# A change to a kernel

A Trainium2 kernel in Tile for eight cores. Each change is traced through the code before it is run; then its result is given, and at the end why.

## The inputs

From the reference program:

~~~python
kernel_name = 'mk_vit_tower_cls_d1_tok_img1024_r4_2f946e'
~~~

The reference program's inputs, by name, type and shape, before any split over the cores:

~~~text
x: bfloat16 [64, 3, 96, 96]
cls_tok: bfloat16 [1, 1, 256]
L0_tok_W: bfloat16 [768, 256]
L0_tok_b: bfloat16 [256]
L0_attn_norm1_w: bfloat16 [256]
L0_attn_norm1_b: bfloat16 [256]
L0_attn_wq: bfloat16 [256, 256]
L0_attn_bq: bfloat16 [256]
L0_attn_wk: bfloat16 [256, 256]
L0_attn_bk: bfloat16 [256]
L0_attn_wv: bfloat16 [256, 256]
L0_attn_bv: bfloat16 [256]
L0_attn_wg: bfloat16 [256, 256]
L0_attn_bg: bfloat16 [256]
L0_attn_wo: bfloat16 [256, 256]
L0_attn_bo: bfloat16 [256]
L0_attn_gn_w: bfloat16 [256]
L0_attn_gn_b: bfloat16 [256]
L0_attn_norm2_w: bfloat16 [256]
L0_attn_norm2_b: bfloat16 [256]
L0_attn_w_in: bfloat16 [256, 1364]
L0_attn_b_in: bfloat16 [1364]
L0_attn_w_out: bfloat16 [682, 256]
L0_attn_b_out: bfloat16 [256]
L0_ffn_gate_w: bfloat16 [64, 256]
L0_ffn_gate_bias: bfloat16 [64]
L0_ffn_eg_w: bfloat16 [64, 128, 256]
L0_ffn_eu_w: bfloat16 [64, 128, 256]
L0_ffn_ed_w: bfloat16 [64, 256, 128]
L0_ffn_sg_w: bfloat16 [256, 256]
L0_ffn_su_w: bfloat16 [256, 256]
L0_ffn_sd_w: bfloat16 [256, 256]
~~~

## The kernel

This version passes the check below. Parts that the changes do not touch are left out, as marked.

~~~python
import numpy as np
from concourse import bass, mybir
BF, F16, F32 = mybir.dt.bfloat16, mybir.dt.float16, mybir.dt.float32
ACT = mybir.ActivationFunctionType
ALU = mybir.AluOpType
AX = mybir.AxisListType
EPS = 1e-5
TILES = [(0, 111), (112, 111), (224, 74)]
FCH = [(j * 128, min(128, 682 - j * 128)) for j in range(6)]
T = 298
def input_shard_spec():
    ax = ("core_a", "core_b", "hbm")
    return {"x": (ax, None, None, None), "L0_ffn_eg_w": (ax, None, None), "L0_ffn_eu_w": (ax, None, None),
            "L0_ffn_ed_w": (ax, None, None)}
def _consts():
# ... lines 16 to 24 left out
        for ch in range(2):
# ... lines 26 to 31 left out
    par = np.zeros((128, 2), np.float32)
# ... lines 33 to 47 left out
    blob = np.concatenate([raw(ident, bf), raw(ident, np.float16), raw(lists, bf), raw(indp, bf), raw(fl, np.float32)], 1)
    return dict(blob=blob.view(bf), D=D.reshape(128, -1).astype(np.float16))
def kernel(tc, ins, outs):
    nc = tc.nc
    out = outs[0]
    C = {k: nc.inline_tensor(v, name="cst_" + k) for k, v in _consts().items()}
# ... lines 54 to 57 left out
    with ExitStack() as es:
        cp = es.enter_context(tc.tile_pool(name="const", bufs=1))
        sp = es.enter_context(tc.tile_pool(name="work", bufs=1))
        dp = es.enter_context(tc.tile_pool(name="dram", bufs=1, space=bass.MemoryType.DRAM))
        def load(eng, shape, src, name, dt=BF):
            t = cp.tile(shape, dt, name=name)
            eng.dma_start(out=t[:], in_=src)
            return t
        epst = cp.tile([128, 2], F32, name="epst")
        nc.vector.memset(epst[:, 0:1], EPS)
        nc.vector.memset(epst[:, 1:2], EPS * EPS)
        zero = cp.tile([128, 256], BF, name="zero")
        nc.vector.memset(zero[:], 0.0)
# ... lines 71 to 88 stand in the diff
        row = 0
        for k in ["norm1_w", "norm1_b", "bq", "bk", "bg"]:
            nc.gpsimd.dma_start(out=vecs[row:row + 2, 0, :], in_=w[k].rearrange("(a p) -> a p", p=128))
            VI[k] = row
            row += 2
        row = 0
        for k in ["gn_w", "gn_b", "norm2_w", "norm2_b"]:
            nc.gpsimd.dma_start(out=vecs[row:row + 2, 1, :], in_=w[k].rearrange("(a p) -> a p", p=128))
            VI[k] = 32 + row
            row += 2
        for k, off in (("bu", 0), ("bgg", 682)):
            nc.gpsimd.dma_start(out=vecs[row:row + 5, 1, :], in_=w["b_in"][off:off + 640].rearrange("(a p) -> a p", p=128))
            nc.gpsimd.dma_start(out=vecs[row + 5:row + 6, 1, 0:42], in_=w["b_in"][off + 640:off + 682][None, :])
            VI[k] = 32 + row
            row += 6
        rows = cp.tile([1, 3, 256], BF, name="rows")
        W = {}
        for k in ["wq", "wk", "wg", "wv"]:
            W[k] = load(nc.sync, [128, 2, 256], w[k].rearrange("(k p) e -> p k e", p=128), k)
        nc.sync.dma_start(out=rows[:, 0, :], in_=w["bv"][None, :])
        wen = cp.tile([128, 8, 3, 256], BF, name="wen", tag="big")
        for a, b in ((0, 2), (2, 8)):
            nc.sync.dma_start(out=wen[:, a:b, 0, :], in_=w["eg_w"][a:b].rearrange("l i h -> i l h"))
            nc.sync.dma_start(out=wen[:, a:b, 1, :], in_=w["eu_w"][a:b].rearrange("l i h -> i l h"))
            nc.sync.dma_start(out=wen[:, a:b, 2, :], in_=w["ed_w"][a:b].rearrange("l (p k) i -> p l (k i)", k=2))
        Dm = load(nc.sync, [128, 4, 444], C["D"][:, :].rearrange("p (r f) -> p r f", r=4), "Dm", F16)
        W["wo"] = load(nc.sync, [128, 2, 256], w["wo"].rearrange("(k p) e -> p k e", p=128), "wo")
        nc.sync.dma_start(out=rows[:, 1, :], in_=w["bo"][None, :])
        w_in = load(nc.sync, [128, 2, 1364], w["w_in"].rearrange("(k p) e -> p k e", p=128), "w_in")
        w_out = cp.tile([128, 6, 256], BF, name="w_out")
        nc.sync.dma_start(out=w_out[:, 0:5, :], in_=w["w_out"][0:640, :].rearrange("(k p) e -> p k e", p=128))
        nc.sync.dma_start(out=w_out[0:42, 5, :], in_=w["w_out"][640:682, :])
        nc.sync.dma_start(out=rows[:, 2, :], in_=w["b_out"][None, :])
        gw = load(nc.sync, [64, 256], w["gate_w"][:, :], "gw")
        gbias = cp.tile([128, 64], BF, name="gbias")
        nc.sync.dma_start(out=gbias[:], in_=w["gate_bias"][None, :].broadcast_to([128, 64]))
        wsn = cp.tile([128, 2, 3, 256], BF, name="wsn")
        nc.sync.dma_start(out=wsn[:, :, 0, :], in_=w["sg_w"].rearrange("(c p) h -> p c h", p=128))
        nc.sync.dma_start(out=wsn[:, :, 1, :], in_=w["su_w"].rearrange("(c p) h -> p c h", p=128))
        for c in range(2):
            nc.sync.dma_start(out=wsn[:, c, 2, :].rearrange("p (k i) -> p k i", k=2),
                              in_=w["sd_w"][:, c * 128:c * 128 + 128].rearrange("(p k) i -> p k i", k=2))
        pinned = cp.tile([1, 1], F32, name="pinned")
        onesr = cp.tile([1, 128], BF, name="onesr")
# ... lines 133 to 139 stand in the diff
                tc.tile_pool(name="wk", bufs=2) as wk:
            def padded(name, width=T):
                t = sp.tile([128, 2, width], F16, name=name)
                nc.gpsimd.memset(t[:, :, 111:112], 0.0)
                nc.gpsimd.memset(t[:, :, 223:224], 0.0)
                return t
            pT = sp.tile([128, 6, 8, 37], BF, name="pT")
            nc.vector.memset(pT[:, :, :, 0:1], 0.0)
            xnT, x2T, xT = padded("xnT"), padded("x2T"), padded("xT", 352)
            nc.gpsimd.memset(xT[:, :, T:352], 0.0)
            sTp = [cp.tile([128, 4, 462], F16, name="sT0"), sp.tile([128, 4, 462], F16, name="sT1")]
            for t in sTp:
                nc.gpsimd.memset(t[:, :, 444:462], 0.0)
            comb = sp.tile([128, 3, 64], F16, name="comb")
            nc.gpsimd.memset(comb[:], 0.0)
            onec = cp.tile([128, 1], F16, name="onec")
            nc.gpsimd.memset(onec[:], 1.0)
            lst = sp.tile([1, 72], I32, name="lst")
            nc.gpsimd.memset(lst[:], 0)
            wsT = sp.tile([128, 2, 6, 128], BF, name="wsT")
            weT = sp.tile([128, 8, 6, 128], BF, name="weT")
            wall = dp.tile([8, 8, 128, 768], BF, name="wall")
            mvs = [sp.tile([128, 3, 2], F32, name=f"mv{i}") for i in range(2)]
            for t in mvs:
                nc.vector.memset(t[:], 1.0)
            vec = [None, None]
            def rsqrt(dst, src, tmp):
                nc.vector.tensor_scalar(dst.bitcast(I32), src.bitcast(I32), -0.5, float(0x5F3759DF), op0=ALU.mult, op1=ALU.add)
                for _ in range(2):
                    nc.vector.scalar_tensor_tensor(tmp, dst, -0.5, dst, op0=ALU.mult, op1=ALU.mult)
                    nc.vector.tensor_tensor(tmp, tmp, src, op=ALU.mult)
                    nc.vector.scalar_tensor_tensor(dst, tmp, 1.5, dst, op0=ALU.add, op1=ALU.mult)
            def prep(src, dst, tag, e1, e2):
                wp = (psS if tag[0] == "S" else ps).tile([128, 6, 128], BF, tag=tag, name="wp")
                sv = src.rearrange("p a f -> p (a f)")
                for b in range(6):
                    nc.tensor.transpose(wp[:, b, :], sv[:, b * 128:b * 128 + 128], identb[:])
                e1(dst[:, 0:4], wp[:, 0:4])
                e2(dst[:, 4:6].rearrange("p a f -> p (a f)").rearrange("p (h k) -> p k h", k=2), wp[:, 4:6])
            ac, vc = nc.scalar.copy, nc.vector.tensor_copy
            es2 = es.enter_context(ExitStack())
            cc = es2.enter_context(tc.collective(replica_groups=[list(range(8))], shared_outs=[wall[:]], sems=1))
            (recv,) = cc.sems
# ... lines 183 to 196 stand in the diff
                vec[a] = cp.tile([128, 32], F32, name=f"vec{a}")
# ... lines 198 to 205 stand in the diff
            h = [sp.tile([128, 256], F32, name=f"h{i}") for i in range(3)]
            x0 = [sp.tile([128, 256], F32, name=f"x0{i}") for i in range(3)]
            def patch(c):
                vc(xr[:, c], xs[:, c].rearrange("p py (gw px) -> p gw py px", px=16))
                pp = ps.tile([128, 6, 96], BF, tag="A", name="pA")
                for g in range(6):
                    nc.tensor.transpose(pp[:, g, :], xr[:, c, g].rearrange("p py px -> p (py px)"), identb[0:96, 0:96])
# ... lines 213 to 313 stand in the diff
            def scores(i):
                t0, n = TILES[i]
                for r in range(4):
                    s = psS.tile([128, 4, 111], F32, tag=f"S{r}", name="sps")
                    for ch in range(2):
                        for j in range(2):
                            nc.tensor.matmul(s[:n, ch * 2 + j, :n], kT[j][r * 32:r * 32 + 32, ch, t0:t0 + n],
                                             qT[r * 32:r * 32 + 32, ch, t0:t0 + n], start=True, stop=True)
                    sps[i, r] = s
            def mask(i, r):
                n = TILES[i][1]
                q3 = lambda a: a.rearrange("p (a q) -> p a q", a=4)[:, :, :n]
                src = sps[i, r][:n, :, :n]
                if r % 2:
                    raw = wk.tile([128, 444], F16, tag="raw")
                    ac(q3(raw[:n]), src)
                    src = q3(raw[:n])
                nc.vector.tensor_tensor(q3(sTp[i % 2][:n, r, 0:444]), src, q3(Dm[:n, r, :]), op=ALU.mult)
            def av(i):
                n = TILES[i][1]
                rp = rps[i] = ps.tile([128, 256], F32, tag="B", name="pB")
                for hd in range(16):
                    ch, r, j = hd // 8, (hd % 8) // 2, hd % 2
                    c0 = (ch * 2 + j) * 111
                    nc.tensor.matmul(rp[:, hd * 16:hd * 16 + 16], sTp[i % 2][:n, r, c0:c0 + 128], vs[i][:n, hd * 16:hd * 16 + 16],
                                     start=True, stop=True)
                sq = sqs[i] = wk.tile([128, 256], F32, tag="sq", name="sq")
                nc.scalar.activation(sq[:n], rp[:n], ACT.Square, scale=0.25)
            def red(i):
                n = TILES[i][1]
                var = vars_[i] = wk.tile([128, 16], F32, tag="var", name="var")
                nc.vector.tensor_reduce(var[:n], sqs[i][:n].rearrange("p (h d) -> p h d", d=16), AX.X, ALU.add)
                nc.scalar.activation(var[:n], var[:n], ACT.Sqrt, bias=epst[:n, 0:1])
            def gnm(i):
                n = TILES[i][1]
                var = vars_[i]
                nc.vector.reciprocal(var[:n], var[:n])
                gn = gns[i] = wk.tile([128, 256], F16, tag="z", name="gn")
                nc.vector.tensor_tensor(gn[:n].rearrange("p (h d) -> p h d", d=16), rps[i][:n].rearrange("p (h d) -> p h d", d=16),
                                        var[:n].unsqueeze(2).broadcast_to([n, 16, 16]), op=ALU.mult)
                tps[i] = tr2(gn, n)
# ... lines 355 to 361 stand in the diff
                    nc.tensor.matmul(ap_[:n], gateb[:, ch, t0:t0 + n], W["wo"][:, ch, :], start=False, stop=False)
                for ch in range(2):
                    nc.tensor.matmul(ap_[:n], mT[:, ch, :n], W["wo"][:, ch, :], start=False, stop=ch == 1)
            def ln2a(i):
                n = TILES[i][1]
                x1 = x1s[i] = wk.tile([128, 256], F32, tag="x1", name="x1")
                nc.vector.tensor_tensor(x1[:n], aps[i][:n], x0[i][:n], op=ALU.add)
                rr[i] = sp.tile([128, 256], F32, name=f"r1{i}")
                nc.gpsimd.tensor_tensor(rr[i][:n], x1[:n], h[i][:n], op=ALU.add)
                hi[i] = sp.tile([128, 256], F16, name=f"hi{i}")
                lo[i] = sp.tile([128, 256], F16, name=f"lo{i}")
                nc.gpsimd.tensor_copy(hi[i][:n], rr[i][:n])
                nc.gpsimd.tensor_tensor(lo[i][:n], rr[i][:n], hi[i][:n], op=ALU.subtract)
                st = wk.tile([128, 6], F32, tag="st")
                mv = wk.tile([128, 2], F32, tag="mv")
                rs = wk.tile([128, 1], F32, tag="rs")
                nc.vector.bn_stats(st[:n], x1[:n])
                nc.vector.bn_aggr(mv[:n], st[:n])
                nc.scalar.activation(rs[:n], mv[:n, 1:2], ACT.Sqrt, bias=epst[:n, 0:1])
                if i == 2:
                    pin(ACT.Silu, rs[0:1, 0:1])
                return mv, rs
# ... lines 384 to 398 stand in the diff
            mask(1, 1)
            red(0)
            mask(1, 2)
            gnm(0)
# ... lines 403 to 408 stand in the diff
            red(1)
            mask(2, 1)
# ... lines 411 to 442 stand in the diff
                gp = ps.tile([128, T], F32, tag="B", name="pB")
                for k in range(2):
                    nc.tensor.matmul(up[:fn], w_in[:, k, f0:f0 + fn], x2T[:, k, :], start=k == 0, stop=k == 1)
                for k in range(2):
                    nc.tensor.matmul(gp[:fn], w_in[:, k, 682 + f0:682 + f0 + fn], x2T[:, k, :], start=k == 0, stop=k == 1)
                s = wk.tile([128, T], F16, tag="s")
                nc.scalar.activation(s[:fn], up[:fn], ACT.Silu, bias=V("bu", j)[:fn])
                f = wk.tile([128, T], F16, tag="f")
                nc.vector.scalar_tensor_tensor(f[:fn], gp[:fn], V("bgg", j)[:fn], s[:fn], op0=ALU.add, op1=ALU.mult)
                if j > 0:
                    ffn_down(j - 1, fl)
                if j == 1:
                    gps = psS.tile([128, 2, 64], BF, tag="S3", name="gps")
# ... lines 456 to 495 stand in the diff
                for k in range(2):
                    nc.tensor.matmul(gp[:], wg(k), xT[:, k, 0:T], start=k == 0, stop=k == 1)
                for k in range(2):
                    nc.tensor.matmul(up[:], wg(2 + k), xT[:, k, 0:T], start=k == 0, stop=k == 1)
                s = wk.tile([128, T], F16, tag="s", name="s")
                nc.scalar.activation(s[:], gp[:], ACT.Silu)
                return s, up
            def down(m, wd, last=False):
                for i, (t0, n) in enumerate(TILES):
                    nc.tensor.matmul(yp[i][:n], m[:, t0:t0 + n], wd, start=False, stop=last, skip_group_check=True)
            sc = sp.tile([128, 3, 64], F32, name="sc")
            nc.scalar.activation(sc[:], lp[:], ACT.Tanh, scale=0.5)
            sh = gu(lambda b: wsT[:, 0, b, :])
            nc.vector.scalar_tensor_tensor(sc[:], sc[:], 0.5, gb32[:].unsqueeze(1).broadcast_to([128, 3, 64]), op0=ALU.mult, op1=ALU.add)
            gs = sp.tile([128, 3, 8], F32, name="gs")
            s4 = sc[:].rearrange("p t (g e) -> p (t g) e", e=8)
            nc.vector.tensor_reduce(gs[:].rearrange("p t g -> p (t g)"), s4, AX.X, ALU.max)
            m8 = sp.tile([128, 3, 8], F32, name="m8")
            for i in range(3):
                nc.vector.max(m8[:, i], gs[:, i])
            nc.vector.tensor_tensor(gs[:], gs[:], m8[:, :, 3:4].broadcast_to([128, 3, 8]), op=ALU.is_ge)
            nc.vector.tensor_tensor(s4, s4, gs[:].rearrange("p t g -> p (t g)").unsqueeze(2).broadcast_to([128, 24, 8]), op=ALU.mult)
            t8 = sp.tile([128, 3, 8], F32, name="t8")
# ... lines 519 to 552 stand in the diff
            vc(lst[:, 4:68], lp_[:])
            vc(lst[:, 0:1], t4[0:1, 1:2])
# ... lines 555 to 561 stand in the diff
                if c:
                    s, up = gu(lambda b: wsT[:, 1, b, :])
                m = wk.tile([128, T], F16, tag="ms", name="ms")
                nc.vector.tensor_tensor(m[:], up[:], s[:], op=ALU.mult)
                ms.append(m)
            for c in range(2):
# ... lines 568 to 575 stand in the diff
            SP = [ENG.SP]
            total = nc.values_load(lst[0:1, 0:1], min_val=1, max_val=64, skip_runtime_bounds_check_because=why)
            def chunk(c, ids):
                if c % 2 == 0:
                    _, ids = nc.values_load_multi_w_load_instructions(lst[0:1, 4 + 2 * c:8 + 2 * c], engines=SP, min_val=0, max_val=63,
# ... lines 581 to 591 stand in the diff
                return ids
            def nest(c, ids):
                ids = chunk(c, ids)
                def end():
                    for k in (2 * c, 2 * c + 1):
                        down(mm[k % 4], wsl[k % NS][:, 512:768], last=k % 2 == 1)
                if c == 31:
# ... lines 599 to 606 left out
            for i, (t0, n) in enumerate(TILES):
                (ac if i == 1 else vc)(fin[i][:n], yp[i][:n])
            es2.close()
        every = [cp.tile([128, 8, 256], BF, name=f"every{i}") for i in range(3)]
        ov = out.rearrange("(r i) n d -> (i n) r d", r=8)
        with tc.collective(replica_groups=[list(range(8))], shared_outs=[e[:] for e in every], sems=3) as c2:
            for i, (t0, n) in enumerate(TILES):
                c2.remote_dma_broadcast_einops(every[i][:n], fin[i][:n], remote_sem=c2.sems[i], repeat="R p f -> S p R f")
            for i, (t0, n) in enumerate(TILES):
                c2.wait_inc(c2.sems[i], 16, acquire=[every[i][:n]])
        for i, (t0, n) in enumerate(TILES):
            (nc.sync, nc.scalar, nc.sync)[i].dma_start(out=ov[i * 111:i * 111 + n], in_=every[i][:n])
~~~

## The check

Each version is built for the chip and then run in the instruction-level simulator with its race detector on. The run must end, and the outputs must be finite and agree with the reference within bounds. A version can fail by a data race, a semaphore race, a deadlock, NaN or inf, wrong values, a read of memory that it has not written, or a refusal by the build. The simulator fills memory that was never written with NaN and refuses most reads of bytes that still belong to an earlier tile. Tile gives a tile its slot at its first write; tiles of one tag take their slots in the order in which the code first writes them, while other ready work may be reordered; a deadlock over slots is found when the kernel is built.

## Change 1, to the kernel above

~~~diff
--- before.py
+++ after.py
@@ -71,18 +71,19 @@
         xs = cp.tile([96, 3, 8, 96], BF, name="xs", tag="xs")
         xv = w["x"].rearrange("b c (g py) w -> c b g (py w)", py=8)
         blob = cp.tile([128, 634], BF, name="blob")
-        nc.scalar.dma_start(out=blob[:, 0:634], in_=C["blob"][:, :])
         tokw = cp.tile([128, 6, 256], BF, name="tokw")
         tv = w["tok_W"].rearrange("(k p) e -> p k e", p=128)
         for c in range(3):
             nc.sync.dma_start(out=xs[:, c].rearrange("p py w -> p (py w)"), in_=xv[c])
+            if c == 0:
+                nc.sync.dma_start(out=blob[:, 0:634], in_=C["blob"][:, :])
         nc.sync.dma_start(out=tokw[:], in_=tv)
         identb, identh = blob[:, 0:128], blob[:, 128:256].bitcast(F16)
         lists, ind = blob[0:64, 256:386], blob[0:2, 386:498]
         iot, par = blob[0:64, 498:628].bitcast(F32), blob[:, 628:632].bitcast(F32)
         clsb = cp.tile([2, 256], BF, name="clsb")
-        nc.scalar.dma_start(out=clsb[0:1, :], in_=w["cls_tok"].rearrange("a b e -> (a b) e"))
-        nc.scalar.dma_start(out=clsb[1:2, :], in_=w["tok_b"][None, :])
+        nc.sync.dma_start(out=clsb[0:1, :], in_=w["cls_tok"].rearrange("a b e -> (a b) e"))
+        nc.sync.dma_start(out=clsb[1:2, :], in_=w["tok_b"][None, :])
         vecs = cp.tile([32, 2, 128], BF, name="vecs")
         nc.gpsimd.memset(vecs[:], 0.0)
         VI = {}
@@ -133,7 +134,7 @@
         nc.gpsimd.memset(onesr[:], 1.0)
         def pin(func, dep):
             nc.scalar.activation(pinned[:], dep, func, bias=epst[0:1, 0:1], scale=0.0)
-        pin(ACT.Silu, epst[0:1, 0:1])
+        pin(ACT.Sqrt, epst[0:1, 0:1])
         V = lambda k, j=0: vec[VI[k] // 32][:, VI[k] % 32 + j:VI[k] % 32 + j + 1]
         with tc.tile_pool(name="psA", bufs=2, space=bass.MemoryType.PSUM) as ps, \
                 tc.tile_pool(name="psS", bufs=1, space=bass.MemoryType.PSUM) as psS, \
@@ -183,14 +184,17 @@
             def send(pc):
                 cc.remote_dma_broadcast_einops(wall[:, 2 * pc:2 * pc + 2], weT[:, 2 * pc:2 * pc + 2].rearrange("p l a f -> p l (a f)"),
                                                remote_sem=recv, repeat="R p l f -> S R l p f")
-            def tr2(z, n, dst_tag="A"):
-                tp = ps.tile([128, 2, 112], F16, tag=dst_tag, name="p" + dst_tag)
+            def tr2(z, n):
+                tp = [ps.tile([128, 112], F16, tag="AB"[ch], name="p" + "AB"[ch]) for ch in range(2)]
                 for ch in range(2):
-                    nc.tensor.transpose(tp[:, ch, :n], z[:n, ch * 128:(ch + 1) * 128], identh[0:n, 0:n])
+                    nc.tensor.transpose(tp[ch][:, :n], z[:n, ch * 128:(ch + 1) * 128], identh[0:n, 0:n])
                 return tp
+            def warm(k):
+                for _ in range(k):
+                    nc.tensor.matmul(dummy[:], zero[:, 0:128], zero[:], start=True, stop=True)
             def affine(tp, n, t0, dst, kw, kb):
-                nc.scalar.activation(dst[:, 0, t0:t0 + n], tp[:, 0, :n], ACT.Identity, bias=V(kb, 0), scale=V(kw, 0))
-                nc.vector.tensor_scalar(dst[:, 1, t0:t0 + n], tp[:, 1, :n], V(kw, 1), V(kb, 1), op0=ALU.mult, op1=ALU.add)
+                nc.scalar.activation(dst[:, 0, t0:t0 + n], tp[0][:, :n], ACT.Identity, bias=V(kb, 0), scale=V(kw, 0))
+                nc.vector.tensor_scalar(dst[:, 1, t0:t0 + n], tp[1][:, :n], V(kw, 1), V(kb, 1), op0=ALU.mult, op1=ALU.add)
             def vec_prep(a):
                 vps = ps.tile([128, 32], BF, tag="A", name="pA")
                 nc.tensor.transpose(vps[:], vecs[:, a], identb[0:32, 0:32])
@@ -198,8 +202,7 @@
                 vc(vec[a][:], vps[:])
             man = es2.enter_context(tc.manual_schedule(engines={ENG.PE, ENG.DVE, ENG.Activation}))
             dummy = psS.tile([128, 256], F32, tag="S3", name="dummy")
-            for _ in range(8):
-                nc.tensor.matmul(dummy[:], zero[:, 0:128], zero[:], start=True, stop=True)
+            warm(11)
             xr = sp.tile([96, 3, 6, 8, 16], BF, name="xr")
             hp = [psS.tile([128, 256], F32, tag=f"S{i}", name=f"hp{i}") for i in range(3)]
             pv = pT[:].rearrange("p k b t -> p k (b t)")
@@ -213,101 +216,111 @@
                 for half in range(2):
                     dst = pT[:, c * 2 + half, :, 1:37].rearrange("p b (gh gw) -> p gw b gh", gw=6)
                     src = pp[:].rearrange("p gw (b gh ph) -> p ph gw b gh", b=8, gh=6)[:, half]
-                    (vc if half else ac)(dst, src)
+                    (vc if c == 1 else ac)(dst, src)
             def embed(i, kc):
                 t0, n = TILES[i]
                 nc.tensor.matmul(hp[i][:n], pv[:, kc, i * 111:i * 111 + n], tokw[:, kc, :], start=kc == 0, stop=False)
             patch(0)
+            warm(2)
             patch(1)
-            for kc in (0, 1):
+            warm(2)
+            patch(2)
+            for kc in range(4):
                 for i in range(3):
                     embed(i, kc)
-            patch(2)
-            for kc in (2, 3):
-                for i in range(3):
-                    embed(i, kc)
-            rs1 = sp.tile([128, 2, 3], F32, name="rs1")
-            ve1 = sp.tile([128, 2, 3], F32, name="ve1")
-            tm1 = sp.tile([128, 2, 3], F32, name="tm1")
-            nm1 = sp.tile([128, 3], F32, name="nm1")
+            wvc = cp.tile([128, 2, 256], F16, name="wvc")
+            mwv = cp.tile([128, 32], F32, name="mwv")
+            bvc = cp.tile([1, 256], F16, name="bvc")
+            mbv = cp.tile([1, 16], F32, name="mbv")
+            wv3 = W["wv"][:].rearrange("p k (h d) -> p (k h) d", d=16)
+            bv3 = rows[:, 0, :].rearrange("p (h d) -> p h d", d=16)
+            nc.vector.tensor_reduce(mwv[:], wv3, AX.X, ALU.add)
+            nc.vector.scalar_tensor_tensor(wvc[:].rearrange("p k (h d) -> p (k h) d", d=16), mwv[:].unsqueeze(2).broadcast_to([128, 32, 16]),
+                                           -1.0 / 16, wv3, op0=ALU.mult, op1=ALU.add)
+            rsx = [sp.tile([128, 1], F32, name=f"rsx{i}") for i in range(3)]
+            mv1, zs, rz = [], [], []
             for i, (t0, n) in enumerate(TILES):
                 embed(i, 4)
                 embed(i, 5)
                 nc.tensor.matmul(hp[i][:n], ind[:, :n], clsb[:], start=False, stop=True)
                 st = wk.tile([128, 6], F32, tag="st")
+                mv = sp.tile([128, 2], F32, name=f"mvx{i}")
+                r2 = sp.tile([128, 1], F32, name=f"rsz{i}")
                 nc.vector.bn_stats(st[:n], hp[i][:n])
-                nc.vector.bn_aggr(mvs[0][:n, i], st[:n])
-            nc.vector.tensor_scalar(ve1[:, 0], mvs[0][:, :, 1], EPS, None, op0=ALU.add)
-            nc.vector.tensor_scalar(ve1[:, 1], mvs[0][:, :, 1], 1.0 + EPS, EPS * EPS, op0=ALU.mult, op1=ALU.add)
-            rsqrt(rs1[:], ve1[:], tm1[:])
-            nc.vector.scalar_tensor_tensor(nm1[:], mvs[0][:, :, 0], -1.0, rs1[:, 1], op0=ALU.mult, op1=ALU.mult)
+                nc.vector.bn_aggr(mv[:n], st[:n])
+                nc.scalar.activation(r2[:n], mv[:n, 1:2], ACT.Sqrt, bias=epst[:n, 1:2], scale=1.0 + EPS)
+                nc.scalar.activation(rsx[i][:n], mv[:n, 1:2], ACT.Sqrt, bias=epst[:n, 0:1])
+                mv1.append(mv)
+                rz.append(r2)
+            def ln1z(i):
+                n = TILES[i][1]
+                nc.vector.reciprocal(rz[i][:n], rz[i][:n])
+                z = wk.tile([128, 256], F16, tag="z", name="z")
+                nc.vector.tensor_scalar(z[:n], hp[i][:n], mv1[i][:n, 0:1], rz[i][:n], op0=ALU.subtract, op1=ALU.mult)
+                return tr2(z, n)
+            tp0 = ln1z(0)
             vec_prep(0)
-            for i, (t0, n) in enumerate(TILES):
-                z = wk.tile([128, 256], F16, tag="z")
-                if i == 1:
-                    nc.vector.tensor_scalar(z[:n], hp[i][:n], mvs[0][:n, i, 0:1], rs1[:n, 1, i:i + 1], op0=ALU.subtract, op1=ALU.mult)
-                else:
-                    nc.scalar.activation(z[:n], hp[i][:n], ACT.Identity, bias=nm1[:n, i:i + 1], scale=rs1[:n, 1, i:i + 1])
-                tp = tr2(z, n)
-                affine(tp, n, t0, xnT, "norm1_w", "norm1_b")
-            wvc = cp.tile([128, 2, 256], F16, name="wvc")
-            mwv = cp.tile([128, 32], F32, name="mwv")
-            bvc = cp.tile([1, 256], F16, name="bvc")
-            mbv = cp.tile([1, 16], F32, name="mbv")
+            ac(h[0][:TILES[0][1]], hp[0][:TILES[0][1]])
+            tp1 = ln1z(1)
+            affine(tp0, TILES[0][1], TILES[0][0], xnT, "norm1_w", "norm1_b")
+            tp2 = ln1z(2)
+            ac(h[1][:TILES[1][1]], hp[1][:TILES[1][1]])
+            affine(tp1, TILES[1][1], TILES[1][0], xnT, "norm1_w", "norm1_b")
+            affine(tp2, TILES[2][1], TILES[2][0], xnT, "norm1_w", "norm1_b")
+            ac(h[2][:TILES[2][1]], hp[2][:TILES[2][1]])
+            for i, (t0, n) in enumerate(TILES):
+                nc.vector.reciprocal(rsx[i][:n], rsx[i][:n])
+                nc.gpsimd.tensor_scalar(x0[i][:n], h[i][:n], mv1[i][:n, 0:1], rsx[i][:n], op0=ALU.subtract, op1=ALU.mult)
             bkm = cp.tile([128, 2], F32, name="bkm")
+            bkm0 = cp.tile([128, 2], F32, name="bkm0")
+            nc.gpsimd.tensor_scalar(bkm0[:], vec[0][:, VI["bk"]:VI["bk"] + 2], par[:, 0:1], None, op0=ALU.mult)
             qT = sp.tile([128, 2, T], F16, name="qT")
             kT = [sp.tile([128, 2, T], F16, name=f"kT{j}") for j in range(2)]
             gate = sp.tile([128, 2, T], F16, name="gate")
             gatew = sp.tile([128, 2, T], F16, name="gatew")
             gateb = sp.tile([128, 2, T], F16, name="gateb")
-            def pr(wm, ch):
-                p = ps.tile([128, T], F32, tag="B", name="pB")
+            def pr(wm, ch, tag):
+                p = ps.tile([128, T], F32, tag=tag, name="p" + tag)
                 for k in range(2):
                     nc.tensor.matmul(p[:], W[wm][:, k, ch * 128:ch * 128 + 128], xnT[:, k, :], start=k == 0, stop=k == 1)
                 return p
+            def vproj(i, tag, e):
+                t0, n = TILES[i]
+                vp = ps.tile([128, 256], F32, tag=tag, name="p" + tag)
+                for k in range(2):
+                    nc.tensor.matmul(vp[:n], xnT[:, k, t0:t0 + n], wvc[:, k, :], start=k == 0, stop=False)
+                nc.tensor.matmul(vp[:n], onesr[:, :n], bvc[:], start=False, stop=True)
+                v = sp.tile([128, 256], F16, name=f"v{i}")
+                e(v[:n], vp[:n])
+                return v
             nc.vector.tensor_scalar(bkm[:], vec[0][:, VI["bk"]:VI["bk"] + 2], par[:, 1:2], None, op0=ALU.mult)
-            for ch in range(2):
-                p = pr("wq", ch)
-                nc.scalar.activation(qT[:, ch, :], p[:], ACT.Identity, bias=V("bq", ch))
-                p = pr("wk", ch)
-                nc.vector.tensor_scalar(kT[0][:, ch, :], p[:], V("bk", ch), par[:, 0:1], op0=ALU.add, op1=ALU.mult)
-                nc.scalar.activation(kT[1][:, ch, :], p[:], ACT.Identity, bias=bkm[:, ch:ch + 1], scale=par[:, 1:2])
-            for i, (t0, n) in enumerate(TILES):
-                (vc if i == 1 else ac)(h[i][:n], hp[i][:n])
-                nc.gpsimd.tensor_scalar(x0[i][:n], h[i][:n], mvs[0][:n, i, 0:1], rs1[:n, 0, i:i + 1], op0=ALU.subtract, op1=ALU.mult)
-            wv3 = W["wv"][:].rearrange("p k (h d) -> p (k h) d", d=16)
-            bv3 = rows[:, 0, :].rearrange("p (h d) -> p h d", d=16)
-            def centre():
-                nc.vector.tensor_reduce(mwv[:], wv3, AX.X, ALU.add)
-                nc.vector.scalar_tensor_tensor(wvc[:].rearrange("p k (h d) -> p (k h) d", d=16), mwv[:].unsqueeze(2).broadcast_to([128, 32, 16]),
-                                               -1.0 / 16, wv3, op0=ALU.mult, op1=ALU.add)
-                nc.vector.tensor_reduce(mbv[:], bv3, AX.X, ALU.add)
-                nc.vector.scalar_tensor_tensor(bvc[:].rearrange("p (h d) -> p h d", d=16), mbv[:].unsqueeze(2).broadcast_to([1, 16, 16]),
-                                               -1.0 / 16, bv3, op0=ALU.mult, op1=ALU.add)
-            centre()
+            nc.vector.tensor_reduce(mbv[:], bv3, AX.X, ALU.add)
+            nc.vector.scalar_tensor_tensor(bvc[:].rearrange("p (h d) -> p h d", d=16), mbv[:].unsqueeze(2).broadcast_to([1, 16, 16]),
+                                           -1.0 / 16, bv3, op0=ALU.mult, op1=ALU.add)
+            p = pr("wq", 0, "A")
+            nc.scalar.activation(qT[:, 0, :], p[:], ACT.Identity, bias=V("bq", 0))
+            p = pr("wk", 0, "B")
+            for j in range(2):
+                nc.vector.tensor_scalar(kT[j][:, 0, :], p[:], V("bk", 0), par[:, j:j + 1], op0=ALU.add, op1=ALU.mult)
+            p = pr("wk", 1, "A")
+            nc.scalar.activation(kT[0][:, 1, :], p[:], ACT.Identity, bias=bkm0[:, 1:2], scale=par[:, 0:1])
+            nc.scalar.activation(kT[1][:, 1, :], p[:], ACT.Identity, bias=bkm[:, 1:2], scale=par[:, 1:2])
+            p = pr("wq", 1, "B")
+            nc.vector.tensor_scalar(qT[:, 1, :], p[:], V("bq", 1), None, op0=ALU.add)
+            pin(ACT.Silu, kT[1][0:1, 1, 0:1])
+            prep(wen[:, 0], weT[:, 0], "S3", vc, vc)
+            g0 = pr("wg", 0, "A")
+            g1 = pr("wg", 1, "B")
+            vs = [vproj(0, "A", vc)]
+            nc.scalar.activation(gate[:, 0, :], g0[:], ACT.Silu, bias=V("bg", 0))
+            vs.append(vproj(1, "B", vc))
+            nc.scalar.activation(gate[:, 1, :], g1[:], ACT.Silu, bias=V("bg", 1))
+            vs.append(vproj(2, "A", ac))
+            prep(wen[:, 1], weT[:, 1], "B", ac, ac)
+            send(0)
             vec_prep(1)
-            vs = []
-            for i, (t0, n) in enumerate(TILES):
-                vp = ps.tile([128, 256], F32, tag="B", name="pB")
-                nc.tensor.matmul(vp[:n], onesr[:, :n], bvc[:], start=True, stop=False)
-                for k in range(2):
-                    nc.tensor.matmul(vp[:n], xnT[:, k, t0:t0 + n], wvc[:, k, :], start=False, stop=k == 1)
-                v = sp.tile([128, 256], F16, name=f"v{i}")
-                (ac if i == 1 else vc)(v[:n], vp[:n])
-                vs.append(v)
-            prep(wen[:, 0], weT[:, 0], "A", ac, vc)
-            prep(wen[:, 1], weT[:, 1], "A", vc, ac)
-            send(0)
-            for ch in range(2):
-                p = pr("wg", ch)
-                nc.scalar.activation(gate[:, ch, :], p[:], ACT.Silu, bias=V("bg", ch))
             for ch in range(2):
                 nc.gpsimd.tensor_scalar(gateb[:, ch, :], gate[:, ch, :], V("gn_b", ch), None, op0=ALU.mult)
-                nc.scalar.activation(gatew[:, ch, :], gate[:, ch, :], ACT.Copy, scale=V("gn_w", ch))
-            prep(wen[:, 2], weT[:, 2], "A", vc, ac)
-            prep(wen[:, 3], weT[:, 3], "A", ac, vc)
-            send(1)
-            pin(ACT.Sqrt, gatew[0:1, 1, 0:1])
             rr, hi, lo = [None] * 3, [None] * 3, [None] * 3
             rps, vars_, gns, x1s, aps, tps, sqs, mTs = ({} for _ in range(8))
             sps = {}
@@ -355,7 +368,8 @@
             def mTf(i):
                 t0, n = TILES[i]
                 mT = wk.tile([128, 2, 111], F16, tag="mT")
-                nc.vector.tensor_tensor(mT[:, :, :n], tps[i][:, :, :n], gatew[:, :, t0:t0 + n], op=ALU.mult)
+                for ch in range(2):
+                    nc.vector.tensor_tensor(mT[:, ch, :n], tps[i][ch][:, :n], gatew[:, ch, t0:t0 + n], op=ALU.mult)
                 ap_ = aps[i] = ps.tile([128, 256], F32, tag="B", name="pB")
                 nc.tensor.matmul(ap_[:n], onesr[:, :n], rows[:, 1, :], start=True, stop=False)
                 for ch in range(2):
@@ -384,15 +398,24 @@
             def ln2b(i, mv, rs):
                 t0, n = TILES[i]
                 nc.vector.reciprocal(rs[:n], rs[:n])
-                z = wk.tile([128, 256], F16, tag="z")
-                nc.vector.tensor_scalar(z[:n], x1s[i][:n], mv[:n, 0:1], rs[:n], op0=ALU.subtract, op1=ALU.mult)
+                z = wk.tile([128, 256], F16, tag="z2", name="z2")
+                if i == 2:
+                    nc.vector.tensor_scalar(z[:n], x1s[i][:n], mv[:n, 0:1], rs[:n], op0=ALU.subtract, op1=ALU.mult)
+                else:
+                    nm = wk.tile([128, 1], F32, tag="nm")
+                    nc.vector.scalar_tensor_tensor(nm[:n], mv[:n, 0:1], -1.0, rs[:n], op0=ALU.mult, op1=ALU.mult)
+                    nc.scalar.activation(z[:n], x1s[i][:n], ACT.Identity, bias=nm[:n], scale=rs[:n])
                 tps[i] = tr2(z, n)
             def ln2c(i):
                 t0, n = TILES[i]
                 affine(tps[i], n, t0, x2T, "norm2_w", "norm2_b")
             scores(0)
-            for r in (1, 0, 3, 2):
+            for r in (0, 1, 2, 3):
                 mask(0, r)
+            for ch in range(2):
+                nc.scalar.activation(gatew[:, ch, :], gate[:, ch, :], ACT.Copy, scale=V("gn_w", ch))
+            pin(ACT.Sqrt, gatew[0:1, 1, 0:1])
+            prep(wen[:, 2], weT[:, 2], "A", ac, ac)
             scores(1)
             av(0)
             mask(1, 0)
@@ -403,6 +426,8 @@
             mask(1, 3)
             mTf(0)
             scores(2)
+            prep(wen[:, 3], weT[:, 3], "A", ac, ac)
+            send(1)
             av(1)
             m0 = ln2a(0)
             mask(2, 0)
@@ -411,32 +436,42 @@
             ln2b(0, *m0)
             gnm(1)
             mask(2, 2)
+            mTf(1)
+            mask(2, 3)
             ln2c(0)
-            mask(2, 3)
-            mTf(1)
+            m1 = ln2a(1)
             av(2)
-            m1 = ln2a(1)
+            prep(wen[:, 4], weT[:, 4], "S0", ac, ac)
+            ln2b(1, *m1)
             red(2)
-            ln2b(1, *m1)
             gnm(2)
-            ln2c(1)
             mTf(2)
-            prep(wen[:, 4], weT[:, 4], "S0", ac, ac)
-            m2 = ln2a(2)
             prep(wen[:, 5], weT[:, 5], "S1", ac, ac)
             send(2)
+            ln2c(1)
+            m2 = ln2a(2)
+            prep(wen[:, 6], weT[:, 6], "S2", vc, vc)
+            yp = [psS.tile([128, 256], F32, tag=f"S{i}", name=f"y{i}") for i in range(3)]
+            def res(i):
+                t0, n = TILES[i]
+                first = i < 2
+                nc.tensor.matmul(yp[i][:n], onesr[:, :n], rows[:, 2, :], start=first, stop=False, skip_group_check=True)
+                for part in (hi, lo):
+                    nc.tensor.matmul(yp[i][:n], identh[0:n, 0:n], part[i][:n], start=False, stop=False, skip_group_check=True)
+            dummy = psS.tile([128, 256], F32, tag="S3", name="dummy2")
+            warm(6)
+            res(0)
+            res(1)
             ln2b(2, *m2)
+            warm(4)
             ln2c(2)
             gT = cp.tile([128, 2, 64], BF, name="gT")
             gb32 = cp.tile([128, 64], F32, name="gb32")
             nc.gpsimd.tensor_scalar(gb32[:], gbias[:], 0.5, None, op0=ALU.add)
-            yp = [psS.tile([128, 256], F32, tag=f"S{i}", name=f"y{i}") for i in range(3)]
-            for i, (t0, n) in enumerate(TILES):
-                nc.tensor.matmul(yp[i][:n], onesr[:, :n], rows[:, 2, :], start=True, stop=False)
             def ffn_down(j, f):
                 fn = FCH[j][1]
                 for i, (t0, n) in enumerate(TILES):
-                    nc.tensor.matmul(yp[i][:n], f[:fn, t0:t0 + n], w_out[:fn, j, :], start=False, stop=j == 5)
+                    nc.tensor.matmul(yp[i][:n], f[:fn, t0:t0 + n], w_out[:fn, j, :], start=j == 0 and i == 2, stop=j == 5, skip_group_check=True)
             fl = None
             for j, (f0, fn) in enumerate(FCH):
                 up = ps.tile([128, T], F32, tag="A", name="pA")
@@ -456,40 +491,47 @@
                     for ch in range(2):
                         nc.tensor.transpose(gps[:, ch, :], gw[:, ch * 128:(ch + 1) * 128], identb[0:64, 0:64])
                     vc(gT[:], gps[:])
-                if j in (2, 3):
-                    prep(wen[:, j + 4], weT[:, j + 4], "S3", vc, ac)
-                if j == 3:
+                if j == 2:
+                    prep(wen[:, 7], weT[:, 7], "S3", ac, ac)
                     send(3)
-                if j in (4, 5):
-                    prep(wsn[:, j - 4], wsT[:, j - 4], "S3", vc, ac)
+                if j == 4:
+                    res(2)
+                if j == 5:
+                    pin(ACT.Sqrt, s[0:1, 0:1])
                 fl = f
-            for i, (t0, n) in enumerate(TILES):
-                for part in (hi, lo):
-                    nc.tensor.matmul(yp[i][:n], identh[0:n, 0:n], part[i][:n], start=False, stop=False)
             ffn_down(5, fl)
-            ve3 = sp.tile([128, 3], F32, name="ve3")
-            rs3 = sp.tile([128, 3], F32, name="rs3")
-            tm3 = sp.tile([128, 3], F32, name="tm3")
-            nm3 = sp.tile([128, 3], F32, name="nm3")
+            lp = psS.tile([128, 3, 64], F32, tag="S3", name="lp")
+            mv3, rs3 = [], []
             for i, (t0, n) in enumerate(TILES):
                 st = wk.tile([128, 6], F32, tag="st")
+                mv = sp.tile([128, 2], F32, name=f"mvy{i}")
+                rs = sp.tile([128, 1], F32, name=f"rsy{i}")
                 nc.vector.bn_stats(st[:n], yp[i][:n])
-                nc.vector.bn_aggr(mvs[1][:n, i], st[:n])
-            nc.vector.tensor_scalar(ve3[:], mvs[1][:, :, 1], EPS, None, op0=ALU.add)
-            rsqrt(rs3[:], ve3[:], tm3[:])
-            nc.vector.scalar_tensor_tensor(nm3[:], mvs[1][:, :, 0], -1.0, rs3[:], op0=ALU.mult, op1=ALU.mult)
-            lp = psS.tile([128, 3, 64], F32, tag="S3", name="lp")
-            for i, (t0, n) in enumerate(TILES):
-                z = wk.tile([128, 256], F16, tag="z")
-                if i == 1:
-                    nc.vector.tensor_scalar(z[:n], yp[i][:n], mvs[1][:n, i, 0:1], rs3[:n, i:i + 1], op0=ALU.subtract, op1=ALU.mult)
-                else:
-                    nc.scalar.activation(z[:n], yp[i][:n], ACT.Identity, bias=nm3[:n, i:i + 1], scale=rs3[:n, i:i + 1])
-                tp = tr2(z, n, "AB"[i % 2])
-                (ac if i == 1 else vc)(xT[:, :, t0:t0 + n], tp[:, :, :n])
-            for i, (t0, n) in enumerate(TILES):
+                nc.vector.bn_aggr(mv[:n], st[:n])
+                nc.scalar.activation(rs[:n], mv[:n, 1:2], ACT.Sqrt, bias=epst[:n, 0:1])
+                mv3.append(mv)
+                rs3.append(rs)
+            pin(ACT.Silu, rs3[2][0:1, 0:1])
+            def ln3z(i):
+                n = TILES[i][1]
+                nc.vector.reciprocal(rs3[i][:n], rs3[i][:n])
+                z = wk.tile([128, 256], F16, tag="z", name="z")
+                nc.vector.tensor_scalar(z[:n], yp[i][:n], mv3[i][:n, 0:1], rs3[i][:n], op0=ALU.subtract, op1=ALU.mult)
+                return tr2(z, n)
+            def ln3t(i, tp):
+                t0, n = TILES[i]
+                vc(xT[:, 0, t0:t0 + n], tp[0][:, :n])
+                ac(xT[:, 1, t0:t0 + n], tp[1][:, :n])
                 for ch in range(2):
                     nc.tensor.matmul(lp[:, i, :], xT[:, ch, t0:t0 + 128], gT[:, ch, :], start=ch == 0, stop=ch == 1)
+            tp0 = ln3z(0)
+            tp1 = ln3z(1)
+            ln3t(0, tp0)
+            tp2 = ln3z(2)
+            ln3t(1, tp1)
+            ln3t(2, tp2)
+            for c in range(2):
+                prep(wsn[:, c], wsT[:, c], "AB"[c], ac, ac)
             def gu(wg):
                 gp = ps.tile([128, T], F32, tag="A", name="pA")
                 up = ps.tile([128, T], F32, tag="B", name="pB")
@@ -519,34 +561,34 @@
             for i in range(3):
                 nc.vector.max(t8[:, i], sc[:, i])
             sm = sp.tile([128, 3], F32, name="sm")
+            cw = sp.tile([128, 3, 64], F16, name="cw")
+            nc.vector.tensor_tensor(cw[:], sc[:], t8[:, :, 5:6].broadcast_to([128, 3, 64]), op=ALU.is_ge)
             nc.vector.tensor_reduce(sm[:], t8[:, :, 0:6], AX.X, ALU.add)
+            nc.vector.tensor_tensor(sc[:], sc[:], cw[:], op=ALU.mult)
             nc.vector.tensor_scalar(sm[:], sm[:], 1e-8, None, op0=ALU.add)
-            nc.vector.reciprocal(sm[:], sm[:])
-            cw = sp.tile([128, 3, 64], F32, name="cw")
-            nc.vector.tensor_tensor(cw[:], sc[:], t8[:, :, 5:6].broadcast_to([128, 3, 64]), op=ALU.is_ge)
-            nc.vector.tensor_tensor(sc[:], sc[:], sm[:].unsqueeze(2).broadcast_to([128, 3, 64]), op=ALU.mult)
-            nc.vector.tensor_tensor(comb[:], sc[:], cw[:], op=ALU.mult)
             cnt = ps.tile([64, 4], F32, tag="A", name="pA")
             for i, (t0, n) in enumerate(TILES):
-                nc.tensor.matmul(cnt[:, 0:1], comb[:n, i, :], onec[:n], start=i == 0, stop=i == 2)
-            ctp = psS.tile([64, T], F16, tag="S3", name="ctp")
-            for i, (t0, n) in enumerate(TILES):
-                m = min(112, T - t0)
-                nc.tensor.transpose(ctp[:, t0:t0 + m], comb[:m, i, :], identh[0:m, 0:m])
+                nc.tensor.matmul(cnt[:, 0:1], cw[:n, i, :], onec[:n], start=i == 0, stop=i == 2)
             used = sp.tile([64, 1], BF, name="used")
             usedf = sp.tile([64, 1], F32, name="usedf")
             nc.vector.tensor_scalar(used[:], cnt[:, 0:1], 0.0, None, op0=ALU.is_gt)
-            nc.vector.tensor_scalar(usedf[:], cnt[:, 0:1], 0.0, None, op0=ALU.is_gt)
-            combT = sp.tile([64, T], F16, name="combT")
-            ac(combT[:], ctp[:])
+            nc.vector.reciprocal(sm[:], sm[:])
             cq = ps.tile([64, 4], F32, tag="B", name="pB")
             nc.tensor.matmul(cq[:, 0:1], lists[:, 0:64], used[:], start=True, stop=True)
             nc.tensor.matmul(cq[:, 1:2], lists[:, 64:128], used[:], start=True, stop=True)
+            nc.vector.tensor_tensor(comb[:], sc[:], sm[:].unsqueeze(2).broadcast_to([128, 3, 64]), op=ALU.mult)
+            vc(usedf[:], used[:])
+            ctp = psS.tile([64, T], F16, tag="S3", name="ctp")
+            for i, (t0, n) in enumerate(TILES):
+                m = min(112, T - t0)
+                nc.tensor.transpose(ctp[:, t0:t0 + m], comb[:m, i, :], identh[0:m, 0:m])
+            combT = sp.tile([64, T], F16, name="combT")
+            ac(combT[:], ctp[:])
             t4 = sp.tile([64, 2], F32, name="t4")
             vc(t4[:], cq[:, 0:2])
             oneh = sp.tile([64, 64], F16, name="oneh")
             nc.vector.tensor_scalar(oneh[:], iot[:, 0:64], t4[:, 0:1], usedf[:], op0=ALU.is_equal, op1=ALU.mult)
-            lp_ = ps.tile([1, 64], F32, tag="A", name="pA")
+            lp_ = ps.tile([1, 64], F32, tag="B", name="pB")
             nc.tensor.matmul(lp_[:], lists[:, 128:129], oneh[:], start=True, stop=True)
             csp = psS.tile([64, T], F32, tag="S3", name="csp")
             nc.tensor.matmul(csp[:], oneh[:], combT[:], start=True, stop=True)
@@ -555,7 +597,9 @@
             combS = sp.tile([64, T], F16, name="combS")
             ac(combS[:], csp[:])
             combD = dp.tile([64, T], F16, name="combD")
-            nc.scalar.dma_start(out=combD[:], in_=combS[:])
+            nc.sync.dma_start(out=combD[:], in_=combS[:])
+            NS, NB = 12, 4
+            cbs = [sp.tile([128, T], F16, name=f"cb{j}") for j in range(NS + NB)]
             ms = []
             s, up = sh
             for c in range(2):
@@ -568,8 +612,11 @@
                 down(ms[c], wsT[:, c, 4:6, :].rearrange("p a f -> p (a f)"))
             cc.wait_inc(recv, 64, acquire=[wall[:]])
             mm = [sp.tile([128, T], F16, name=f"mm{j}") for j in range(4)]
-            NS = 12
-            cbs = [sp.tile([128, T], F16, name=f"cb{j}") for j in range(NS)]
+            for k in range(NB):
+                cbp = ps.tile([128, T], F32, tag="AB"[k % 2], name="p" + "AB"[k % 2])
+                nc.tensor.matmul(cbp[:], oneh[:, k:k + 1].broadcast_to([64, 128]), combT[:], start=True, stop=True)
+                ac(cbs[NS + k][:], cbp[:])
+            cbk = lambda k: cbs[NS + k] if k < NB else cbs[k % NS]
             wsl = [sp.tile([128, 768], BF, name=f"wsl{j}") for j in range(NS)]
             wflat = wall[:].rearrange("r l p f -> (r l) p f")
             why = "the list holds numbers of experts, 0 to 63, and their count is 1 to 64"
@@ -581,11 +628,12 @@
                                                                       skip_runtime_bounds_check_because=why)
                 for k in (2 * c, 2 * c + 1):
                     nc.sync.dma_start(out=wsl[k % NS][:], in_=wflat[bass.ds(ids[k % 4], 1)].rearrange("e p f -> (e p) f"))
-                    nc.sync.dma_start(out=cbs[k % NS][:], in_=combD[k:k + 1, :].broadcast_to([128, T]))
+                    if k >= NB:
+                        nc.sync.dma_start(out=cbk(k)[:], in_=combD[k:k + 1, :].broadcast_to([128, T]))
                 for k in (2 * c, 2 * c + 1):
                     s, up = gu(lambda b: wsl[k % NS][:, b * 128:b * 128 + 128])
                     uc = wk.tile([128, T], F16, tag="uc", name="uc")
-                    nc.vector.tensor_tensor(uc[:], s[:], cbs[k % NS][:], op=ALU.mult)
+                    nc.vector.tensor_tensor(uc[:], s[:], cbk(k)[:], op=ALU.mult)
                     if k >= 2:
                         down(mm[(k - 2) % 4], wsl[(k - 2) % NS][:, 512:768])
                     nc.vector.tensor_tensor(mm[k % 4][:], up[:], uc[:], op=ALU.mult)
~~~

### Trace

1. The hunks in order.
   - Loads: `blob` and `clsb` move to the sync queue.
   - First `pin` becomes Sqrt.
   - `tr2` uses two tiles, tags A and B. `warm` is new and `affine` follows `tr2`.
   - Patch and embed are reordered. LN1 uses per-tile `mvx`, `rsx` and `rsz` with Sqrt.
   - Projections alternate tags A and B, and `bkm0` is new. `gatew` moves behind `mask(0, r)`.
   - `mTf` works per half. `ln2b` uses tag z2 and `nm`.
   - `prep` calls move (S0 to S3, A, B). `res` seeds `yp`, and `dummy2` is in S3.
   - LN3 becomes `ln3z` and `ln3t`, with the `lp` matmuls inside `ln3t`. `wsn` preps use A and B.
   - Router: `cw`, `cnt`, `comb` and `lp_` (now tag B).
   - Experts: four on-chip broadcasts `cbs[NS + k]`; `combD` goes on sync.

2. Loads. Every consumer of `blob` and `clsb` still reads the tile that these DMAs write, so Tile orders them. `epst` has both columns set by memset before `bias=epst[:n, 1:2]`. The value sqrt((1+EPS)·var + EPS²) is the former `ve1[:, 1]`. Closed.

3. `tr2`: does n = 111, an odd count, damage a neighbour? The Trainium skill's PSUM page says a 2-byte transpose writes whole 4-byte words, and that an odd count zeroes the half-word after the last element. Column 111 lies inside the `[128, 112]` tile and `[:, :n]` never reads it. Closed.

4. LN1 slots, bufs 2. A takes tp0, vps, tp1, tp2; B takes tp0, tp1, tp2. `affine(tp0, ...)` stands before `tp2 = ln1z(2)`, so tp2's B slot is freed by a DVE instruction that does not depend on tp2. `vec_prep(0)` precedes the first `affine`, so `vec[0]` exists. `x0` on GpSimd reads `h`, `mv1` and `rsx`, all SBUF, so its ban on PSUM is respected. Closed.

5. Projections. (p + bk)·par0 equals p·par0 + bk·par0, which is `bkm0`. A runs wq0, wk1, g0, v0, v2; B runs wk0, wq1, g1, v1, wen1. v2 needs the slot of g0 or of v0, and the Silu on g0 and the copy of v0 both stand before it. S3 runs dummy, then the wen0 prep, then `sps[0, 3]`. Closed.

6. Attention slots.
   - B runs rp0, tps0, ap0, rp1, tps0', tps1, ap1, rp2, tps1', tps2, ap2. At `gnm(1)` the reads of rp1 precede `tr2`, leaving tps0' and tps1. `mTf(1)` reads tps1 before ap1 is first written.
   - At `mTf(2)` the live ones are tps1' and tps2, and tps2 is read first. Even if ap2 took tps1's slot, the B half of `ln2c(1)` is a DVE read with no dependence on ap2.
   - For A, tps1' and tps2 coexist, and `ln2c(1)` frees tps1' before `ln2b(2)`.
   - `tps[i]` is overwritten by `ln2b(i)` only after `mTf(i)`.

   No cycle.

7. Sends. `send(0)` follows preps 0 and 1, `send(1)` 2 and 3, `send(2)` 4 and 5, `send(3)` 6 and 7. Four sends still meet `cc.wait_inc(recv, 64, ...)`, the former count. Closed.

8. `yp`. `res(0)` and `res(1)` start with `start=first`. For i = 2 the first matmul is `ffn_down(0)` with `start=j == 0 and i == 2`; `res(2)` at j = 4 accumulates. Each bank is opened once and the last is `ffn_down(5)` with stop. The S0 to S2 preps are evacuated before `yp` takes the bank. `dummy2` in S3 comes after `mask(2, 3)` and ends before `gps`. Closed.

9. `ln3t`. Writes: `vc(xT[:, 0, t0:t0 + n], tp[0][:, :n])` and the `ac` for half 1. Read directly after: `nc.tensor.matmul(lp[:, i, :], xT[:, ch, t0:t0 + 128], gT[:, ch, :], ...)`. Are all 128 columns written at that point?
   - i = 0: the write covers columns 0 to 110, the read covers 0 to 127. `padded` sets 111 and 223, and a memset sets 298 to 351. Columns 112 to 127 belong to tile 1, written by `ln3t(1, tp1)`, which stands after `tp2 = ln3z(2)`.
   - i = 1: the write covers 112 to 222, the read 112 to 239. Columns 224 to 239 come only from `ln3t(2, tp2)`.
   - i = 2: the read covers 224 to 351: 224 to 297 just written, 298 to 351 memset. Complete.

   The removed version wrote all three tiles in one loop and ran the `lp` matmuls in a second, so it had no such gap.

10. Could anything else have written those columns, or can the order save it? `xT` is a bufs=1 tile of `sp` under its own name; the printed writes are the pad memsets and `ln3t`. The PE stands in `tc.manual_schedule(engines={ENG.PE, ENG.DVE, ENG.Activation})`, so the matmuls stay in code order. At the traced read of 112 to 127 there is no writer to depend on. The later tile-1 write becomes a write after that read, so it is held behind the matmul. The read of unwritten bytes therefore occurs on every schedule.

11. What follows in value: the stationary columns 112 to 127 become partitions 112 to 127 of `lp[:, 0, :]`, and likewise for i = 1. Those lanes are NaN, and the Tanh reads all 128. Later reads stop at `cw[:n, i, :]` and `comb[:m, i, :]` with m ≤ 112, so the final output might stay finite. The check, however, counts the unwritten read itself.

12. Router. `cnt` uses 0/1 flags; `comb` is sc·cw/sm as before. On B, the shared `up` stays live through `cq` and `lp_`; `vc(t4[:], cq[:, 0:2])` frees `cq` before `lp_`, and slots come from the free pool. No cycle.

13. Experts. `cbk(k)` gives `cbs[12..15]` for k < 4 and `cbs[k % 12]` otherwise. Every k ≥ 4 has its DMA and every k < 4 its matmul and `ac`. The broadcast of `oneh[:, k:k + 1]` repeats a source on 64 partitions to 128 columns, giving row k of `csp`. Closed.

14. Weighing. The one fault found is the `lp` matmul of tile 0, then of tile 1, reading `xT` columns that the next tile has not yet filled. It is certain and comes before any router value. Its first form is a read of never-written memory, whose NaN could also be named as the symptom. Forecast: failure by an unwritten read.

Verdict before the run: it reads memory that it has not written, or goes out of bounds (chance of passing: 6 in 100).

### Result

The version read memory that it had not written, or went out of bounds.

~~~text
concourse.bass_interp.WorkerFailure: Worker process crashed during simulation: 1 (exit code 1), 3 (exit code 1), 5 (exit code 1), 6 (exit code 1)
Worker 1 raised RuntimeError: Attempt to read data for sbuf tensor xT_191 (id: 31) accessed memory that's partially uninitialized
(The other workers' errors are in this exception's `raised`, and on stderr.)
~~~

## Trying a fix

Steps 9 and 10 found this. Worker 1's `xT_191` is `xT`, "partially uninitialized" because `t0:t0 + 128` passes the 111 columns `ln3t` wrote. With the 128-column reads and the writes to `xT` otherwise kept, the repair must place the `lp` matmuls behind all three writes; narrowing them alone would leave `lp` lanes unwritten under the full-width Tanh.

~~~diff
--- before.py
+++ after.py
@@ -523,6 +523,4 @@
                 vc(xT[:, 0, t0:t0 + n], tp[0][:, :n])
                 ac(xT[:, 1, t0:t0 + n], tp[1][:, :n])
-                for ch in range(2):
-                    nc.tensor.matmul(lp[:, i, :], xT[:, ch, t0:t0 + 128], gT[:, ch, :], start=ch == 0, stop=ch == 1)
             tp0 = ln3z(0)
             tp1 = ln3z(1)
@@ -531,4 +529,7 @@
             ln3t(1, tp1)
             ln3t(2, tp2)
+            for i, (t0, n) in enumerate(TILES):
+                for ch in range(2):
+                    nc.tensor.matmul(lp[:, i, :], xT[:, ch, t0:t0 + 128], gT[:, ch, :], start=ch == 0, stop=ch == 1)
             for c in range(2):
                 prep(wsn[:, c], wsT[:, c], "AB"[c], ac, ac)
~~~

After `ln3t(2, tp2)`, columns 0 to 351 of `xT` are all written, pads included, so the three reads see only written data. No tile or slot is added: the transposes of `ln3z(2)` wait only for copies on DVE and Activation, never for `lp`. The remaining risk is a fault behind this read, in the router or in the stationary operand made by broadcasting `oneh`. Both looked sound in the trace, so a pass is likely. Chance of passing: 87 in 100.

The patched version passed the check.

The pass confirms that the late `lp` loop cures the unwritten read; the patched version was not run on a chip. It gives up the interleaving of the `lp` matmuls with the tiles. The sentence that the repair "must place the `lp` matmuls behind all three writes" is too strict: tile 0's pair needed only `ln3t(0, tp0)` and `ln3t(1, tp1)` before it, and only the pairs of tiles 1 and 2 need `ln3t(2, tp2)`. The forecast says the transposes of `ln3z(2)` "wait only for copies"; they also wait for `nc.vector.tensor_scalar(z[:n], ...)`, still never for `lp`.

## Why change 1 failed

The deciding rule is the simulator's, as stated under the check: no read of unwritten bytes. Before the change a first loop wrote every tile of `xT`, and a second loop ran the `lp` matmuls.

On a chip, not run, stale columns would reach only partitions 112 to 127 of `lp` for tiles 0 and 1. The Vector engine's lanes are independent along the free dimension, and later `cw[:n, i, :]` and `comb[:m, i, :]`, m at most 112, leave those partitions out. By the code only the checker objects.

The trace in hindsight. Steps 9 and 10 decided it, and both hold. Step 2 misnames one value: the former `ve1[:, 1]` is (1+EPS)·var + EPS² without the root, and the reciprocal of the new root is what `rsqrt` put in `rs1[:, 1]`, so its closing stands. In step 8, `ffn_down(5)` is the last matmul into `yp` only up to LN3, since `down` adds to the same banks later. Recounted: 224 + 128 = 352, and for tile 1, which starts at column 112, 224 − 112 = 112 and 239 − 112 = 127, so step 11's partitions hold.

Step 7 closed on "the former count" without arithmetic: four broadcasts at 16 each make 64, and the patched version keeps those sends and that wait.

The result settles step 14's doubt about naming: the read itself was refused. The patched version's pass leaves steps 4 to 8, 12 and 13 without a fault seen in the simulator.

To carry over. When two loops are merged so that each tile is consumed right after it is written, compare the width of the read with the width of that one write, since a fixed 128-column read may depend on the next tile's columns.
